# A change to a kernel

A Trainium2 kernel in raw Bass. Each change is traced through the code before it is run; then its result is given, and at the end why.

## The inputs

From the reference program:

~~~python
kernel_name = 'mk_flamingo_gated_d1_seqx_r4_4a5adc'
~~~

The reference program's inputs, by name, type and shape:

~~~text
x: float32 [32, 128, 1024]
ctx_4096: float32 [32, 128, 1024]
g_xattn: float32 [1]
g_ffn: float32 [1]
L0_xattn_Wq: float32 [1024, 1024]
L0_xattn_bq: float32 [1024]
L0_xattn_Wk: float32 [1024, 256]
L0_xattn_bk: float32 [256]
L0_xattn_Wv: float32 [1024, 256]
L0_xattn_bv: float32 [256]
L0_xattn_Wo: float32 [1024, 1024]
L0_xattn_bo: float32 [1024]
L0_ffn_weight: float32 [1024, 1024]
L0_ffn_bias: float32 [1024]
L0_ffn_lora_A: float32 [3, 16, 1024]
L0_ffn_lora_B: float32 [3, 1024, 16]
L0_ffn_lora_start_indices: int32 [4]
~~~

## The kernel

This version passes the check below. Parts that the changes do not touch are left out, as marked.

~~~python
from contextlib import ExitStack
import concourse.bass as bass
from concourse import mybir
F32 = mybir.dt.float32
F32R = mybir.dt.float32r
I32 = mybir.dt.int32
ALU = mybir.AluOpType
ACT = mybir.ActivationFunctionType
AX_X = mybir.AxisListType.X
P = 128
BATCHES = 32
PAIRS = BATCHES // 2
EMBED = 1024
KC = EMBED // P
NUM_KV = 8
GROUPS = 4
DH = 32
KVD = NUM_KV * DH
HALF = EMBED // 2
UNITS = 8
SCALE = float(DH) ** -0.5
EPS = 1e-5
ADAPTERS = 3
RANK = 16
LR = ADAPTERS * RANK
LO_ROW = 64
STACK = LO_ROW + LR
DMA = 16
HOMES = 188 * 1024
TERMS = 3
GROUP_MM = KC * TERMS
PAIR_GROUPS = 12
FIRST_Q = 4
Q_STACK_TERMS = (0, 0, 1)
K_STACK_TERMS = (0, 1, 0)
S_ROWS = 3 * DH
class Step:
    def __init__(self, offset, loop=0, per=1):
        self.n = loop * per + offset
        self.offset, self.loop, self.per = offset, loop, per
    def __add__(self, k):
        return Step(self.offset + k, self.loop, self.per)
    def const(self):
        return isinstance(self.n, int)
    def within(self, count):
        return not self.const() or 0 <= self.n < count
    def at(self, n):
        return self.const() and self.n == n
    def slot(self, k):
        return self.n % k if self.const() else self.offset % k
    def uses(self, k):
        return self.n // k if self.const() else self.loop * (self.per // k) + self.offset // k
def need(engine, semaphore, count):
    if not isinstance(count, int) or count > 0:
        engine.wait_ge(semaphore, count)
def unit_of(a, s):
    return (a, s) if s >= 0 else (a + (-1), s + UNITS)
def flat(t):
    return t.rearrange("p a b -> p (a b)") if len(t.shape) == 3 else t.rearrange("p a b c -> p (a b c)")
def wide_k(t):
    return t.rearrange("p (k n) -> p k n", k=2)
class Memory:
    def __init__(self, nc, ctx):
        def sb(name, shape, dt=F32):
            return ctx.enter_context(nc.sbuf_tensor(name, shape, dt))
        def sem(name):
            return ctx.enter_context(nc.semaphore(name))
        def pair(name, shape, dt=F32):
            return [sb(f"{name}{i}", shape, dt) for i in range(2)]
        def hi_lo(name, shape):
            return [sb(f"{name}_{t}", shape, F32R) for t in ("hi", "lo")]
        self.sem = sem
        start, size = nc.bump_sbuf(HOMES)
        def home(name, shape, dt, offset):
            assert 0 <= offset < size - start
            return nc.alloc_sbuf_tensor_at(name, shape, dt, offset=start + offset)
        KB = 1024
        self.wide = [home(f"wide_{t}", [P, KC, EMBED], F32R, (60 + 32 * i) * KB) for i, t in enumerate(("hi", "lo"))]
        self.wkv = [home(f"wkv_{t}", [P, KC, 2 * KVD], F32R, (124 + 16 * i) * KB) for i, t in enumerate(("hi", "lo"))]
        wide_raw, wkv_raw = home("wide_raw", [P, KC, EMBED], F32, 92 * KB), home("wkv_raw", [P, KC, 2 * KVD], F32, 140 * KB)
        self.wide_raw, self.wkv_raw = wide_raw, wkv_raw
        self.wos = [[t[:, :, :] for t in self.wkv], [t[:, :, 0:HALF] for t in self.wide]]
        self.q_stack = [home(f"q_stack{i}", [P, 4, KC, P], F32R, (156 + 16 * i) * KB) for i in range(2)]
        self.wf_raw = [wide_raw[:, :, HALF:EMBED], home("wf_right_raw", [P, KC, HALF], F32, 172 * KB)[:, :, :]]
        self.wo_raw = [wkv_raw[:, :, :], wide_raw[:, :, 0:HALF]]
        self.wfs = [[t[:, :, HALF:EMBED] for t in self.wide],
                    [t[:, :, :, :].rearrange("p j c q -> p (j c q)").rearrange("p (k n) -> p k n", k=KC)
                     for t in self.q_stack]]
        self.cT_raw = home("cT_raw", [P, KC, 2, P], F32, 8 * KB)
        self.lb_raw = home("lb_raw", [STACK, EMBED], F32, 28 * KB)
        self.cT, self.xT = ([home(f"{n}_{t}", [P, KC, 2, P], F32R, (at + 8 * i) * KB) for i, t in enumerate(("hi", "lo"))]
                            for n, at in (("cT", 0), ("xT", 16)))
        self.probs = [home(f"probs{i}", [P, GROUPS, P], F32, 2 * i * KB) for i in range(4)]
        self.probsT = [home(f"probsT{i}", [P, GROUPS, P], F32, (8 + 2 * i) * KB) for i in range(4)]
        self.x1_out = [home(f"x1_out{i}", [P, EMBED], F32, (16 + 4 * i) * KB) for i in range(2)]
        x2T_even = [home(f"x2T_{t}", [P, KC, P], F32R, 4 * i * KB) for i, t in enumerate(("hi", "lo"))]
        self.x2_full = [home(f"x2_full{i}", [P, KC, P], F32, (8 + 4 * i) * KB) for i in range(2)]
        self.out_sb = self.x1_out
        self.lb_hi, self.lb_lo = (home(f"lb_{t}", [STACK, EMBED], F32R, (24 + 4 * i) * KB) for i, t in enumerate(("hi", "lo")))
        self.x_nat = [home(f"x_nat{i}", [P, EMBED], F32, (32 + 4 * i) * KB) for i in range(2)]
        self.atT = [home(f"atT_{t}", [P, KC, P], F32R, (32 + 4 * i) * KB) for i, t in enumerate(("hi", "lo"))]
        self.x2T = [x2T_even, self.atT]
        self.k_stack = [home(f"k_stack{i}", [P, 4, 2, P], F32R, (40 + 4 * i) * KB) for i in range(2)]
        self.k_out = [home(f"k_out_{t}", [P, 2, 2, P], F32R, (44 + 2 * i) * KB) for i, t in enumerate(("hi", "lo"))]
        self.ones = home("ones", [P, P], F32, 40 * KB)
        self.diagonals = [home(f"diagonals{i}", [P, 2, P], F32, (41 + i) * KB) for i in range(2)]
        self.raw_x = [home(f"raw_x{i}", [P, EMBED], F32, (48 + 4 * i) * KB) for i in range(2)]
        self.x1 = [home(f"x1_{i}", [P, EMBED], F32, (40 + 4 * i) * KB) for i in range(4)]
        self.bo_row = home("bo_row", [P, EMBED], F32, 56 * KB)
        self.x2_row = home("x2_row", [P, EMBED], F32, 56 * KB)
        self.q_ring = [[sb(f"q_ring{i}_{t}", [P, 2, 2, P], F32R) for t in ("hi", "lo")] for i in range(2)]
        self.v_out = sb("v_out", [P, 2, KVD])
        self.moments = pair("moments", [P, P, 2])
        self.values = pair("values", [P, KVD])
        self.la = sb("la", [P, KC, LR])
        self.uT = sb("uT", [STACK, P], F32R)
        self.u_odd = sb("u_odd", [LR, P])
        self.bq_col = sb("bq_col", [P, KC])
        self.bk_col = sb("bk_col", [P, 2])
        self.bv_row = sb("bv_row", [P, KVD])
        self.gates = sb("gates", [P, 2])
        self.tanhs = sb("tanhs", [P, 2])
        self.mask = sb("mask", [P, BATCHES])
        self.row_f = sb("row_f", [P, 1])
        self.ident = sb("ident", [P, P])
        self.minus_half = sb("minus_half", [P, 1])
        self.row_max, self.neg_max, self.row_sum, self.inv_sum = (
            sb(n, [P, UNITS, GROUPS]) for n in ("row_max", "neg_max", "row_sum", "inv_sum"))
        self.stats = pair("stats", [P, 2, 6])
        self.mean_var = pair("mean_var", [P, 2])
        self.var_eps = pair("var_eps", [P, 1])
        self.rstd = sb("rstd", [P, 1])
        self.starts_i, self.starts_f = sb("starts_i", [P, ADAPTERS + 1], I32), sb("starts_f", [P, ADAPTERS + 1])
        self.batch_i, self.batch_f = sb("batch_i", [P, BATCHES], I32), sb("batch_f", [P, BATCHES])
        self.begun = sb("begun", [P, BATCHES])
        self.row_i, self.row_step, self.begun_at = sb("row_i", [P, 1], I32), sb("row_step", [P, 1]), sb("begun_at", [P, 1])
        bank = [ctx.enter_context(nc.psum_tensor(f"bank{i}", [P, HALF], F32)) for i in range(8)]
        self.p_ps = bank[4:8]
        self.score_ps, self.turn_ps, self.at_ps, self.o_ps = bank[0:2], bank[2:4], bank[4], bank[5:7]
        self.f_ps, self.u_ps = bank[0:2], [bank[4], bank[7]]
        self.spread_ps = bank[0:2]
        self.moments_dram = nc.dram_tensor("moments_d", (BATCHES, P, 2), F32).ap()
        self.q_dram = nc.dram_tensor("queries", (PAIRS, 2, P, 2, EMBED), F32).ap()
        self.k_dram = nc.dram_tensor("keys", (PAIRS, 2, P, 2, KVD), F32).ap()
        self.v_dram = nc.dram_tensor("values_d", (PAIRS, P, 2, KVD), F32).ap()
        self.x1_dram = nc.dram_tensor("attended", (BATCHES, P, EMBED), F32).ap()
class Signals:
    def __init__(self, sem):
        def two(name):
            return [sem(f"{name}{i}") for i in range(2)]
        self.c_loaded, self.xt_loaded, self.x_nat_loaded = two("c_loaded"), two("xt_loaded"), two("x_nat_loaded")
        self.w_loaded = [sem(f"w_loaded{i}") for i in range(16)]
        self.w_hi, self.w_lo = sem("w_hi"), [sem("w_lo_by_dve"), sem("w_lo_by_pool")]
        self.moments_stored, self.moments_loaded = two("moments_stored"), two("moments_loaded")
        self.ones_ready, self.diagonals_ready, self.spread = sem("ones_ready"), sem("diagonals_ready"), sem("spread")
        self.c_hi, self.c_lo, self.x_hi, self.x_lo = (sem(n) for n in ("c_hi", "c_lo", "x_hi", "x_lo"))
        self.projected, self.p_hi, self.drained = sem("projected"), sem("p_hi"), sem("drained")
        self.q_stored, self.k_stored, self.v_stored = two("q_stored"), sem("k_stored"), sem("v_stored")
        self.stats_ready, self.mean_ready, self.var_ready, self.rstd_ready = (
            sem(n) for n in ("stats_ready", "mean_ready", "var_ready", "rstd_ready"))
        self.x_centred, self.xn_ready = sem("x_centred"), sem("xn_ready")
        self.starts_loaded, self.batch_ready, self.mask_steps = sem("starts_loaded"), sem("batch_ready"), sem("mask_steps")
        self.bq_loaded, self.bk_loaded, self.bv_loaded = sem("bq_loaded"), sem("bk_loaded"), sem("bv_loaded")
        self.gates_loaded, self.gates_ready = sem("gates_loaded"), sem("gates_ready")
        self.bo_loaded, self.bo_scaled = sem("bo_loaded"), sem("bo_scaled")
        self.ident_zeroed, self.ident_ready = sem("ident_zeroed"), sem("ident_ready")
        self.wo_loaded = [sem(f"wo_loaded{i}") for i in range(8)]
        self.wo_hi, self.wo_lo = sem("wo_hi"), [sem("wo_lo_by_dve"), sem("wo_lo_by_pool")]
        self.qk_loaded, self.v_loaded, self.x_in_loaded = two("qk_loaded"), two("v_loaded"), two("x_in_loaded")
        self.scored, self.row_max_ready, self.neg_max_ready = sem("scored"), sem("row_max_ready"), sem("neg_max_ready")
        self.exp_done, self.inv_ready, self.probs_ready = sem("exp_done"), sem("inv_ready"), sem("probs_ready")
        self.probs_turned, self.probsT_ready = sem("probs_turned"), [sem("probsT_by_act"), sem("probsT_by_dve")]
        self.values_summed, self.at_hi, self.at_lo = sem("values_summed"), sem("at_hi"), sem("at_lo")
        self.x_biased, self.o_done, self.x1_ready = sem("x_biased"), sem("o_done"), sem("x1_ready")
        self.x1_stored = two("x1_stored")
        self.wf_loaded = [sem(f"wf_loaded{i}") for i in range(8)]
        self.wf_hi, self.wf_lo = sem("wf_hi"), [sem("wf_lo_by_dve"), sem("wf_lo_by_pool")]
        self.la_loaded = sem("la_loaded")
        self.lb_zeroed, self.lb_loaded, self.lb_hi, self.lb_lo = (
            sem(n) for n in ("lb_zeroed", "lb_loaded", "lb_hi_ready", "lb_lo_ready"))
        self.ones_set = sem("ones_set")
        self.x1_loaded = [sem(f"x1_loaded{i}") for i in range(4)]
        self.stats2, self.mean2, self.var2, self.rstd2, self.x2_ready = (
            sem(n) for n in ("stats2_ready", "mean2_ready", "var2_ready", "rstd2_ready", "x2_ready"))
        self.x2_turned, self.x2_hi, self.x2_full, self.x2_lo = (
# ... lines 186 to 189 left out
def q_slot(kv):
    return kv // 2 % 2, kv // 4
def by_turns(sems, w):
    return sems[w % 2], w // 2 + 1
def projection_loop(engine, slot):
    def body(i):
        for s in range(PAIR_GROUPS):
            slot(i, s)
    body(Step(0))
    with engine.Fori(0, PAIRS - 3) as loop:
        body(Step(1, loop))
    body(Step(PAIRS - 2))
    for s in range(FIRST_Q):
        slot(Step(PAIRS - 1), s)
def attention_loop(engine, body):
    body(Step(0))
    body(Step(1))
    with engine.Fori(0, 14) as loop:
        body(Step(2, loop, 2))
        body(Step(3, loop, 2))
    for n in range(30, BATCHES + 1):
        body(Step(n))
def feed_forward_loop(engine, body):
    body(Step(0))
    with engine.Fori(0, 7) as loop:
        for k in range(1, 5):
            body(Step(k, loop, 4))
    for n in range(29, BATCHES + 1):
        body(Step(n))
def wf_low(sems, w):
    return (sems[1], w // 2 - 1) if w in (5, 7) else (sems[0], w + 1 if w < 4 else w // 2 + 3)
LAST = Step(PAIRS - 1)
ALL_GROUPS = PAIRS * PAIR_GROUPS
KEYS_AND_VALUES_DONE = ALL_GROUPS - PAIR_GROUPS + FIRST_Q
def w_piece(m, w):
    k = 2 * (w % 4)
    if w < 8:
        return [t[:, k:k + 2, w // 4 * KVD:(w // 4 + 1) * KVD] for t in m.wkv + [m.wkv_raw]]
    return [t[:, k:k + 2, (w // 4 - 2) * HALF:(w // 4 - 1) * HALF] for t in m.wide + [m.wide_raw]]
def wo_piece(m, w):
    k = 2 * (w % 4)
    return [t[:, k:k + 2, :] for t in m.wos[w // 4] + [m.wo_raw[w // 4]]]
def wf_piece(m, w):
    k = 2 * (w % 4)
    return [t[:, k:k + 2, :] for t in m.wfs[w // 4] + [m.wf_raw[w // 4]]]
def sync_program(nc, sp, m, g, args):
    wk_v, wv_v, wq_v, wo_v, wf_v = (args[n].rearrange("(k p) n -> p k n", p=P) for n in ("wk", "wv", "wq", "wo", "w_t"))
    def load_c(i, b):
        if not i.within(PAIRS):
            return
        src = args["ctx"][i.n * 2 + b]
        need(sp, g.projected, i.n * PAIR_GROUPS - PAIR_GROUPS + FIRST_Q)
        sp.dma_start(m.cT_raw[:, :, b, :], src.rearrange("p (k t) -> p k t", k=KC)).then_inc(g.c_loaded[b], DMA)
    def load_xt(i, b):
        if not i.within(PAIRS):
            return
        src = args["x_t"][i.n * 2 + b]
        need(sp, g.x_lo, i.n * 2 - 1 + b)
        sp.dma_start(m.raw_x[b][:, :], src).then_inc(g.xt_loaded[b], DMA)
    def load_x_nat(i, b):
        if not i.within(PAIRS):
            return
        src = args["x"][i.n * 2 + b]
        need(sp, g.stats_ready, i.n * 4 - 2 + 2 * b)
        sp.dma_start(m.x_nat[b][:, :], src).then_inc(g.x_nat_loaded[b], DMA)
    def store_moments(i, b):
        if not i.within(PAIRS):
            return
        dst = m.moments_dram[i.n * 2 + b]
        need(sp, g.rstd_ready, i.n * 2 + b + 1)
        sp.dma_start(dst, m.mean_var[b][:, :]).then_inc(g.moments_stored[b], DMA)
    def spread_moments(i, b):
        if not i.within(PAIRS):
            return
        src = m.moments_dram[i.n * 2 + b]
        need(sp, g.moments_stored[b], i.n * DMA)
        sp.dma_start(m.moments[b][:, :, :], src.partition_broadcast(P)).then_inc(
            g.moments_loaded[b], DMA)
    def store_q(i, cp):
        if not i.within(PAIRS):
            return
        dst = [m.q_dram[i.n, t, :, :, cp * 2 * P:(cp + 1) * 2 * P] for t in range(2)]
        need(sp, g.drained, i.n * PAIR_GROUPS + FIRST_Q + 2 * cp + 2)
        for t in range(2):
            sp.dma_start(dst[t],
                         m.q_ring[cp % 2][t][:, :, :, :].rearrange("p b c q -> p b (c q)").bitcast(F32)).then_inc(
                             g.q_stored[cp % 2], DMA)
    def store_k(i):
        dst = [m.k_dram[i.n, t] for t in range(2)]
        need(sp, g.drained, i.n * PAIR_GROUPS + 2)
        for t in range(2):
            sp.dma_start(dst[t], m.k_out[t][:, :, :, :].rearrange("p b h q -> p b (h q)").bitcast(F32)).then_inc(
                g.k_stored, DMA)
    def store_v(i):
        dst = m.v_dram[i.n]
        need(sp, g.drained, i.n * PAIR_GROUPS + 4)
        sp.dma_start(dst, m.v_out[:, :, :]).then_inc(g.v_stored, DMA)
    def load_w(w):
        k = 2 * (w % 4)
        src = (wk_v[:, k:k + 2, :], wv_v[:, k:k + 2, :], wq_v[:, k:k + 2, 0:HALF], wq_v[:, k:k + 2, HALF:])[w // 4]
        sp.dma_start(w_piece(m, w)[2], src).then_inc(g.w_loaded[w], DMA)
    def load_wo(h):
        sp.wait_ge(g.projected, KEYS_AND_VALUES_DONE + 4 * h)
        for w in range(4 * h, 4 * h + 4):
            k = 2 * (w % 4)
            sp.dma_start(wo_piece(m, w)[2], wo_v[:, k:k + 2, h * HALF:(h + 1) * HALF]).then_inc(
                g.wo_loaded[w], DMA)
    def load_wf(h):
        for w in range(4 * h, 4 * h + 4):
            k = 2 * (w % 4)
            sp.dma_start(wf_piece(m, w)[2], wf_v[:, k:k + 2, h * HALF:(h + 1) * HALF]).then_inc(
                g.wf_loaded[w], DMA)
# ... lines 302 to 327 left out
    def load_q_stack(b):
# ... lines 329 to 335 left out
        need(sp, g.scored, b.n * UNITS - UNITS)
        for row, t in enumerate(Q_STACK_TERMS):
            sp.dma_start(m.q_stack[par][row * DH:(row + 1) * DH, :, :, :].rearrange("p j c q -> p j (c q)").bitcast(F32),
                         src[t].rearrange("(j d) n -> d j n", d=DH)).then_inc(
                             g.qk_loaded[par], DMA)
    def load_k_stack(b):
        if not b.within(BATCHES):
            return
        par = b.slot(2)
        src = [m.k_dram[b.uses(2), t, :, par, :] for t in range(2)]
        for row, t in enumerate(K_STACK_TERMS):
            sp.dma_start(m.k_stack[par][row * DH:(row + 1) * DH, :, :, :].rearrange("p r h q -> p r (h q)").bitcast(F32),
                         src[t].rearrange("(r d) n -> d r n", d=DH)).then_inc(
                             g.qk_loaded[par], DMA)
    def load_values(b):
        if not b.within(BATCHES):
            return
        par = b.slot(2)
        src = m.v_dram[b.uses(2), :, par, :]
        need(sp, g.values_summed, b.n * 2 - 2)
        sp.dma_start(m.values[par][:, :], src).then_inc(g.v_loaded[par], DMA)
    def load_x_in(b):
        if not b.within(BATCHES):
            return
        par = b.slot(2)
        need(sp, g.x1_ready, b.n * 2 - 2)
        sp.dma_start(m.raw_x[par][:, :], args["x"][b.n]).then_inc(g.x_in_loaded[par], DMA)
    def store_x1(b):
        if not b.within(BATCHES):
            return
        par = b.slot(2)
        need(sp, g.x1_ready, b.n * 2 + 2)
        sp.dma_start(m.x1_dram[b.n], m.x1_out[par][:, :]).then_inc(g.x1_stored[par], DMA)
    def load_x1(b):
        if not b.within(BATCHES):
            return
        if b.const() and b.n < 4:
            stored = b.uses(2) * DMA + DMA
            need(sp, (g.scored, g.x1_ready)[b.n // 2], ((BATCHES - 1 + b.n) * UNITS, (BATCHES - 3 + b.n) * 2)[b.n // 2])
        else:
            stored = BATCHES // 2 * DMA
            need(sp, g.out_ready, b.n * 2 - 6)
        sp.wait_ge(g.x1_stored[b.slot(2)], stored)
        sp.dma_start(m.x1[b.slot(4)][:, :], m.x1_dram[b.n]).then_inc(g.x1_loaded[b.slot(4)], DMA)
    def attention(a):
# ... lines 381 to 403 left out
        if a.at(BATCHES - 2):
            sp.wait_ge(g.lb_zeroed, 1)
            for rows, src in ((slice(0, LR), args["lora_b_t"]), (slice(LR, LR + 1), args["bias"].unsqueeze(0)),
                              (slice(LO_ROW, STACK), args["lora_b_t"])):
                sp.dma_start(m.lb_raw[rows, :], src).then_inc(g.lb_loaded, DMA)
            load_wf(0)
        if a.at(BATCHES - 1):
# ... lines 411 to 420 left out
    def store_out(b):
        if not b.within(BATCHES):
            return
        need(sp, g.out_ready, b.n * 2 + 2)
        sp.dma_start(args["out"][b.n], m.out_sb[b.slot(2)][:, :]).then_inc(g.out_stored[b.slot(2)], DMA)
    def feed_forward(i):
        store_out(i + (-1))
        load_x1(i + 3)
# ... lines 429 to 463 left out
def tensor_program(nc, pe, m, g):
    def project(i, group, first, n):
        bank = m.p_ps[group % 4]
        for r in range(first, first + n):
# ... lines 468 to 482 left out
            else:
                out = bank[:, 0:2 * P]
                weights = m.wide[term % 2][:, k, (group - FIRST_Q) * P:(group - FIRST_Q + 1) * P]
                data = m.xT[term // 2][:, k].rearrange("p b t -> p (b t)")
            mm = nc.tensor.matmul(out, weights, data, start=(r == 0), stop=(r == GROUP_MM - 1))
        if first + n == GROUP_MM:
            mm.then_inc(g.projected, 1)
    def scores(b, s):
# ... lines 491 to 497 left out
        for j in range(GROUPS):
            mm = nc.tensor.matmul(m.score_ps[s % 2][:, j * P:(j + 1) * P],
                                  m.q_stack[par][0:S_ROWS, j, s, :],
                                  m.k_stack[par][0:S_ROWS, r, half, :], start=True, stop=True)
        mm.then_inc(g.scored, 1)
    def turn_probs(b, s):
        if not b.within(BATCHES):
            return
        need(pe, g.probs_ready, b.n * UNITS + s + 1)
        need(pe, g.probsT_ready[s % 2], b.n * 4 + s // 2)
        for j in range(GROUPS):
            mm = nc.tensor.transpose(m.turn_ps[s % 2][:, j * P:(j + 1) * P], m.probs[s % 4][:, j, :], m.ident[:, :])
        mm.then_inc(g.probs_turned, 1)
    def sum_values(b, half):
# ... lines 512 to 521 left out
        for r in range(4):
            kv = 4 * half + r
            mm = nc.tensor.matmul(m.at_ps[r * DH:(r + 1) * DH, :], m.values[par][:, kv * DH:(kv + 1) * DH],
                                  flat(m.probsT[r][:, :, :]), start=True, stop=True)
        mm.then_inc(g.values_summed, 1)
    def out_projection(b, first, n):
        if not b.within(BATCHES):
            return
        for q in range(first, first + n):
# ... lines 531 to 533 left out
            if r == 0:
                need(pe, g.at_lo, b.n * 2 + half + 1)
                if half == 0:
                    need(pe, g.x1_ready, b.n * 2 + h - 1)
            if b.at(0) and r % (2 * TERMS) == 0:
                pe.wait_ge(*by_turns(g.wo_lo, 4 * h + k // 2))
                if q == 0:
                    pe.wait_ge(g.drained, ALL_GROUPS)
            mm = nc.tensor.matmul(m.o_ps[h][:, :], m.atT[term // 2][:, k, :], m.wos[h][term % 2][:, k, :],
                                  start=(half == 0 and r == 0), stop=(half == 1 and r == GROUP_MM // 2 - 1))
            if half == 1 and r == GROUP_MM // 2 - 1:
                mm.then_inc(g.o_done, 1)
    def fill(a, s, part):
        if a.at(0):
            project(LAST, FIRST_Q + s, 12 * part, 12)
        else:
            out_projection(a + (-1), 6 * s + 3 * part, 3)
    def attention(a):
        for s in range(UNITS):
            scores(a, s)
            fill(a, s, 0)
            if s == 6:
                sum_values(a, 0)
            if s == 2:
                sum_values(a + (-1), 1)
            turn_probs(*unit_of(a, s - 2))
            if a.at(BATCHES) and s == 5:
                turn_x2(Step(0))
            fill(a, s, 1)
    def turn_x2(b):
        if not b.within(BATCHES):
            return
        need(pe, g.x2_ready, b.n + 1)
        for f in range(2):
            if b.at(0):
                pe.wait_ge(g.probsT_ready[f], BATCHES * 4)
            need(pe, g.x2_lo, b.n * 2 + f - 1)
            for c in range(4):
                k = 4 * f + c
                mm = nc.tensor.transpose(m.turn_ps[f][:, c * P:(c + 1) * P], m.x2_row[:, k * P:(k + 1) * P], m.ident[:, :])
            mm.then_inc(g.x2_turned, 1)
    def lora_down(b):
        if not b.within(BATCHES):
            return
        if b.at(0):
            pe.wait_ge(g.la_loaded, DMA)
            pe.wait_ge(g.at_lo, 2 * BATCHES)
        need(pe, g.x2_full, b.n * 2 + 2)
        need(pe, g.u_lo, b.n)
        for k in range(KC):
            row = LO_ROW * (k % 2)
            mm = nc.tensor.matmul(m.u_ps[k % 2][row:row + LR, 0:P], m.la[:, k, :], m.x2_full[b.slot(2)][:, k, :],
                                  start=(k < 2), stop=(k >= KC - 2))
        mm.then_inc(g.u_done, 1)
    def feed(b, h):
        if not b.within(BATCHES):
            return
        if b.at(0):
            pe.wait_ge(g.exp_done, BATCHES * UNITS)
        need(pe, g.x2_lo, b.n * 2 + 2)
        need(pe, g.out_ready, b.n * 2 + h - 1)
        x2T = m.x2T[b.slot(2)]
        for r in range(GROUP_MM):
            k, term = divmod(r, TERMS)
            if b.at(0) and r % (2 * TERMS) == 0:
                pe.wait_ge(*wf_low(g.wf_lo, 4 * h + k // 2))
            nc.tensor.matmul(m.f_ps[h][:, :], x2T[term // 2][:, k, :], m.wfs[h][term % 2][:, k, :],
                             start=(r == 0), stop=False)
        if b.at(0):
            pe.wait_ge(g.lb_lo, 1)
        need(pe, g.u_lo, b.n + 1)
        cols = slice(h * HALF, (h + 1) * HALF)
        nc.tensor.matmul(m.f_ps[h][:, :], m.uT[:, :], m.lb_hi[:, cols], start=False, stop=False)
        nc.tensor.matmul(m.f_ps[h][:, :], m.uT[0:LR + 1, :], m.lb_lo[0:LR + 1, cols], start=False,
                         stop=True).then_inc(g.f_done, 1)
    def feed_forward(i):
        lora_down(i)
        feed(i, 0)
        turn_x2(i + 1)
        feed(i, 1)
    def spread_moments(b):
        if b == 0:
            pe.wait_ge(g.ones_ready, 1)
        pe.wait_ge(g.diagonals_ready, 2 * b + 2)
        nc.tensor.matmul(m.spread_ps[b][:, 0:2 * P], m.ones[:, :], m.diagonals[b][:, :, :].rearrange("p s t -> p (s t)"),
                         start=True, stop=True).then_inc(g.spread, 1)
    def projection(i, s):
        if i.at(0) and s in (2, 3):
            spread_moments(s - 2)
        project(i, s, 0, GROUP_MM)
    pe.wait_ge(g.ident_ready, 1)
    projection_loop(pe, projection)
    attention_loop(pe, attention)
    feed_forward_loop(pe, feed_forward)
def scalar_program(nc, act, m, g):
    def split_w(w):
        hi, _, raw = w_piece(m, w)
        act.wait_ge(g.w_loaded[w], DMA)
        nc.scalar.activation(hi, raw, ACT.Copy).then_inc(g.w_hi, 1)
    def split_wo(w):
        hi, _, raw = wo_piece(m, w)
        act.wait_ge(g.wo_loaded[w], DMA)
        nc.scalar.activation(hi, raw, ACT.Copy).then_inc(g.wo_hi, 1)
    def split_wf(w):
        hi, _, raw = wf_piece(m, w)
        act.wait_ge(g.wf_loaded[w], DMA)
        if w == 0:
            act.wait_ge(g.projected, ALL_GROUPS)
        nc.scalar.activation(hi, raw, ACT.Copy).then_inc(g.wf_hi, 1)
    def context_high(i, b):
        if not i.within(PAIRS):
            return
        need(act, g.c_loaded[b], i.n * DMA + DMA)
        need(act, g.projected, i.n * PAIR_GROUPS - PAIR_GROUPS + FIRST_Q)
        nc.scalar.activation(m.cT[0][:, :, b, :], m.cT_raw[:, :, b, :], ACT.Copy).then_inc(g.c_hi, 1)
    def x_high(i, b):
        need(act, g.xn_ready, i.n * 2 + b + 1)
        need(act, g.projected, i.n * PAIR_GROUPS)
        nc.scalar.activation(m.xT[0][:, :, b, :], m.raw_x[b][:, :].rearrange("p (k t) -> p k t", k=KC),
                             ACT.Copy).then_inc(g.x_hi, 1)
    def drain_high(i, group):
        if not i.within(PAIRS) or 2 <= group < FIRST_Q:
            return
        need(act, g.projected, i.n * PAIR_GROUPS + group + 1)
        ps = m.p_ps[group % 4][:, 0:2 * P].rearrange("p (b t) -> p b t", b=2)
        if group < 2:
            if i.at(0) and group == 0:
                act.wait_ge(g.bk_loaded, DMA)
            need(act, g.k_stored, i.n * 2 * DMA)
            out, bias = m.k_out[0][:, :, group, :], m.bk_col[:, group:group + 1]
        else:
            kv = group - FIRST_Q
            if i.at(0) and kv == 0:
                act.wait_ge(g.bq_loaded, DMA)
            slot, use = q_slot(kv)
            need(act, g.q_stored[slot], (i.n * 2 + use) * 2 * DMA)
            out, bias = m.q_ring[slot][0][:, :, kv % 2, :], m.bq_col[:, kv:kv + 1]
        nc.scalar.activation(out, ps, ACT.Identity, bias=bias).then_inc(g.p_hi, 1)
    def projection(i, s):
        if s == 0:
            drain_high(i + (-1), PAIR_GROUPS - 1)
            if not i.at(0):
                x_high(i, 0)
                x_high(i, 1)
        elif not (i.at(0) and s <= 2):
            drain_high(i, s - 1)
        if s == 6:
            context_high(i + 1, 0)
        if s == 7:
            context_high(i + 1, 1)
    def exponentials(b, s):
        if not b.within(BATCHES):
            return
        if b.at(0) and s == 0:
            act.wait_ge(g.projected, KEYS_AND_VALUES_DONE)
        need(act, g.neg_max_ready, b.n * UNITS + s + 1)
        need(act, g.probs_turned, b.n * UNITS + s - 3)
        for j in range(GROUPS):
            ins = nc.scalar.activation(m.probs[s % 4][:, j, :], m.score_ps[s % 2][:, j * P:(j + 1) * P],
                                       ACT.Exp, bias=m.neg_max[:, s, j:j + 1], scale=SCALE,
                                       accum_out=m.row_sum[:, s, j:j + 1])
        ins.then_inc(g.exp_done, 1)
    def copy_probsT(b, s):
        if not b.within(BATCHES) or s % 2:
            return
        need(act, g.probs_turned, b.n * UNITS + s + 1)
        need(act, g.values_summed, b.n * 2 - 1 + s // 4)
        nc.scalar.activation(flat(m.probsT[s % 4][:, :, :]), m.turn_ps[s % 2][:, :], ACT.Copy).then_inc(g.probsT_ready[0], 1)
    def at_high(b, half):
        if not b.within(BATCHES):
            return
        need(act, g.values_summed, b.n * 2 + half + 1)
        need(act, g.o_done, b.n * 2 - 2 + half)
        nc.scalar.activation(flat(m.atT[0][:, 4 * half:4 * half + 4, :]), m.at_ps[:, :], ACT.Copy).then_inc(g.at_hi, 1)
    def attention(a):
        for s in range(UNITS):
# ... lines 710 to 723 left out
            if a.at(BATCHES - 1):
                if s == 2:
                    act.wait_ge(g.lb_loaded, 3 * DMA)
                    nc.scalar.activation(m.lb_hi[:, :], m.lb_raw[:, :], ACT.Copy).then_inc(g.lb_hi, 1)
                if s >= 4:
                    split_wf(s - 4)
# ... lines 730 to 734 left out
    def high_x2(b):
        if not b.within(BATCHES):
            return
        need(act, g.f_done, b.n * 2 - 2)
        need(act, g.u_done, b.n - 1)
        for f in range(2):
            need(act, g.x2_turned, b.n * 2 + f + 1)
            part = slice(4 * f, 4 * f + 4)
            nc.scalar.activation(flat(m.x2T[b.slot(2)][0][:, part, :]), m.turn_ps[f][:, :], ACT.Copy).then_inc(g.x2_hi, 1)
            nc.scalar.activation(flat(m.x2_full[b.slot(2)][:, part, :]), m.turn_ps[f][:, :],
                                 ACT.Copy).then_inc(g.x2_full, 1)
# ... lines 746 to 762 left out
def vector_program(nc, dve, m, g):
    def low_of(piece, sems, count):
        hi, lo, raw = piece
        nc.vector.tensor_tensor(lo, raw, hi, ALU.subtract).then_inc(sems[0], 1)
    def split_w(w):
        dve.wait_ge(g.w_hi, w + 1)
        low_of(w_piece(m, w), g.w_lo, w)
    def split_wo(w):
        dve.wait_ge(g.wo_hi, w + 1)
        low_of(wo_piece(m, w), g.wo_lo, w)
    def split_wf(w):
        dve.wait_ge(g.wf_hi, w + 1)
        low_of(wf_piece(m, w), g.wf_lo, w)
    def x_low(i, b):
        need(dve, g.x_hi, i.n * 2 + b + 1)
        nc.vector.tensor_tensor(m.xT[1][:, :, b, :], m.raw_x[b][:, :].rearrange("p (k t) -> p k t", k=KC),
                                m.xT[0][:, :, b, :], ALU.subtract).then_inc(g.x_lo, 1)
    def drain_low(i, group):
# ... lines 781 to 791 left out
        if group < 2:
            need(dve, g.p_hi, i.n * 10 + group + 1)
            hi, lo = (t[:, :, group, :] for t in m.k_out)
            bias = m.bk_col[:, group:group + 1]
        else:
            kv = group - FIRST_Q
            need(dve, g.p_hi, i.n * 10 + kv + 3)
            hi, lo = (t[:, :, kv % 2, :] for t in m.q_ring[q_slot(kv)[0]])
            bias = m.bq_col[:, kv:kv + 1]
        nc.vector.scalar_tensor_tensor(out=lo, in0=ps, scalar=bias, in1=hi, op0=ALU.add,
                                       op1=ALU.subtract).then_inc(g.drained, 1)
    def row_stats(i, b):
        if not i.within(PAIRS):
            return
        need(dve, g.x_nat_loaded[b], i.n * DMA + DMA)
        for h in range(2):
            nc.vector.bn_stats(m.stats[b][:, h, :], m.x_nat[b][:, h * HALF:(h + 1) * HALF]).then_inc(g.stats_ready, 1)
    def before_variance(i, b):
        if i.within(PAIRS):
            need(dve, g.stats_ready, i.n * 4 + 2 * b + 2)
            need(dve, g.moments_stored[b], i.n * DMA - DMA)
    def variance(i, b):
        if not i.within(PAIRS):
            return
        nc.vector.bn_aggr(m.mean_var[b][:, :], flat(m.stats[b][:, :, :])).then_inc(g.mean_ready, 1)
        need(dve, g.mean_ready, i.n * 2 + b + 1)
        nc.vector.tensor_scalar(m.var_eps[b][:, :], m.mean_var[b][:, 1:2], EPS, None, ALU.add).then_inc(g.var_ready, 1)
    def centre(i, b):
        if not i.within(PAIRS):
            return
        need(dve, g.xt_loaded[b], i.n * DMA + DMA)
        if i.at(0):
            dve.wait_ge(g.spread, b + 1)
        else:
            need(dve, g.moments_loaded[b], i.n * DMA)
        t = m.raw_x[b][:, :].rearrange("p (k t) -> p k t", k=KC)
        mean = m.spread_ps[b][:, 0:P] if i.at(0) else m.moments[b][:, :, 0]
        mean = mean.unsqueeze(1).broadcast_to([P, KC, P])
        nc.vector.tensor_tensor(t, t, mean, ALU.subtract).then_inc(g.x_centred, 1)
    def scale(i, b):
        if not i.within(PAIRS):
            return
        need(dve, g.x_centred, i.n * 2 + b + 1)
        t = m.raw_x[b][:, :].rearrange("p (k t) -> p k t", k=KC)
        rstd = m.spread_ps[b][:, P:2 * P] if i.at(0) else m.moments[b][:, :, 1]
        rstd = rstd.unsqueeze(1).broadcast_to([P, KC, P])
        nc.vector.tensor_tensor(t, t, rstd, ALU.mult).then_inc(g.xn_ready, 1)
    def projection(i, s):
        if s == 0:
            drain_low(i + (-1), PAIR_GROUPS - 1)
        if s in (0, 1) and not i.at(0):
            x_low(i, s)
        if s in (9, 10):
            before_variance(i + 2, s - 9)
        if s > (2 if i.at(0) else 0):
            drain_low(i, s - 1)
        if i.at(0) and s in (3, 4):
            split_w(6 + 2 * s)
        if s in (4, 6):
            centre(i + 1, s // 2 - 2)
        if s in (5, 7):
            scale(i + 1, s // 2 - 2)
        if s == 8:
            row_stats(i + 2, 0)
        if s == 9:
            variance(i + 2, 0)
            row_stats(i + 2, 1)
        if s == 10:
            variance(i + 2, 1)
        if i.at(0) and s == 11:
            adapter_masks()
    def adapter_masks():
        dve.wait_ge(g.starts_loaded, DMA)
        dve.wait_ge(g.batch_ready, 2)
        nc.vector.tensor_copy(m.starts_f[:, :], m.starts_i[:, :]).then_inc(g.mask_steps, 1)
        nc.vector.tensor_copy(m.batch_f[:, :], m.batch_i[:, :]).then_inc(g.mask_steps, 1)
        nc.vector.tensor_copy(m.row_f[:, :], m.row_i[:, :]).then_inc(g.mask_steps, 1)
        dve.wait_ge(g.mask_steps, 3)
        nc.vector.tensor_scalar(m.begun[:, :], m.batch_f[:, :], m.starts_f[:, 0:1], None, ALU.is_ge).then_inc(g.mask_steps, 1)
        for k in range(1, ADAPTERS + 1):
            dve.wait_ge(g.mask_steps, 3 + k)
            nc.vector.scalar_tensor_tensor(out=m.begun[:, :], in0=m.batch_f[:, :], scalar=m.starts_f[:, k:k + 1],
                                           in1=m.begun[:, :], op0=ALU.is_ge, op1=ALU.add).then_inc(g.mask_steps, 1)
        dve.wait_ge(g.mask_steps, 4 + ADAPTERS)
        nc.vector.tensor_scalar(m.begun_at[:, :], m.row_f[:, :], float(RANK), 2.0, ALU.is_ge, ALU.add).then_inc(g.mask_steps, 1)
        steps = 5 + ADAPTERS
        for at_row, by in ((2 * RANK, 1.0), (LO_ROW, -2.0), (LO_ROW + RANK, 1.0), (LO_ROW + 2 * RANK, 1.0)):
            dve.wait_ge(g.mask_steps, steps)
            nc.vector.tensor_scalar(m.row_step[:, :], m.row_f[:, :], float(at_row), by, ALU.is_ge,
                                    ALU.mult).then_inc(g.mask_steps, 1)
            dve.wait_ge(g.mask_steps, steps + 1)
            nc.vector.tensor_tensor(m.begun_at[:, :], m.begun_at[:, :], m.row_step[:, :], ALU.add).then_inc(g.mask_steps, 1)
            steps += 2
        dve.wait_ge(g.mask_steps, steps)
        nc.vector.tensor_scalar(m.mask[:, :], m.begun[:, :], float(ADAPTERS + 1), m.begun_at[:, 0:1], ALU.min,
                                ALU.is_equal).then_inc(g.mask_steps, 1)
        nc.vector.tensor_scalar(m.uT[LO_ROW // 2:LO_ROW, :],
                                m.row_f[LO_ROW // 2:LO_ROW, 0:1].broadcast_to([LO_ROW // 2, P]), float(LR), None,
                                ALU.is_equal).then_inc(g.ones_set, 1)
        dve.wait_ge(g.mask_steps, steps + 1)
        dve.wait_ge(g.ones_set, 1)
    def maxima(b, s):
        if not b.within(BATCHES):
            return
        need(dve, g.scored, b.n * UNITS + s + 1)
        nc.vector.tensor_reduce(m.row_max[:, s, :], m.score_ps[s % 2][:, :].rearrange("p (g k) -> p g k", g=GROUPS),
                                AX_X, ALU.max).then_inc(g.row_max_ready, 1)
        need(dve, g.row_max_ready, b.n * UNITS + s + 1)
        nc.vector.tensor_scalar(m.neg_max[:, s, :], m.row_max[:, s, :], -SCALE, None, ALU.mult).then_inc(g.neg_max_ready, 1)
    def inverse_sums(b, s):
        if not b.within(BATCHES):
            return
        need(dve, g.exp_done, b.n * UNITS + s + 1)
        nc.vector.reciprocal(m.inv_sum[:, s, :], m.row_sum[:, s, :]).then_inc(g.inv_ready, 1)
    def copy_probsT(b, s):
        if not b.within(BATCHES) or s % 2 == 0:
            return
        need(dve, g.probs_turned, b.n * UNITS + s + 1)
        need(dve, g.values_summed, b.n * 2 - 1 + s // 4)
        nc.vector.tensor_copy(flat(m.probsT[s % 4][:, :, :]), m.turn_ps[s % 2][:, :]).then_inc(g.probsT_ready[1], 1)
    def at_low(b, half):
        if not b.within(BATCHES):
            return
        need(dve, g.at_hi, b.n * 2 + half + 1)
        hi, lo = (flat(t[:, 4 * half:4 * half + 4, :]) for t in m.atT)
        nc.vector.tensor_tensor(lo, m.at_ps[:, :], hi, ALU.subtract).then_inc(g.at_lo, 1)
    def attended(b, h):
        if not b.within(BATCHES):
            return
        par = b.slot(2)
        cols = slice(h * HALF, (h + 1) * HALF)
        need(dve, g.o_done, b.n * 2 + h + 1)
        need(dve, g.x_biased, b.n + 1)
        need(dve, g.x1_stored[par], b.uses(2) * DMA)
        nc.vector.scalar_tensor_tensor(out=m.x1_out[par][:, cols], in0=m.o_ps[h][:, :], scalar=m.tanhs[:, 0:1],
                                       in1=m.raw_x[par][:, cols], op0=ALU.mult, op1=ALU.add).then_inc(g.x1_ready, 1)
    def attention(a):
        for s in range(UNITS):
            maxima(a, s)
            inverse_sums(*unit_of(a, s - 1))
            if s == 0:
                attended(a + (-2), 1)
            if s == 6:
                attended(a + (-1), 0)
                at_low(a, 0)
            if s == 2:
                at_low(a + (-1), 1)
            copy_probsT(*unit_of(a, s - 2))
            if a.at(0):
                drain_low(LAST, FIRST_Q + s - 1)
                if s in (3, 5, 7):
                    split_wo(s - 3)
                if s == 1:
                    dve.wait_ge(g.gates_ready, 1)
                    dve.wait_ge(g.bo_loaded, DMA)
                    nc.vector.tensor_scalar(m.bo_row[:, :], m.bo_row[:, :], m.tanhs[:, 0:1], None,
                                            ALU.mult).then_inc(g.bo_scaled, 1)
            if a.at(1):
                if s == 0:
                    drain_low(LAST, PAIR_GROUPS - 1)
                if s == 1:
                    split_wo(6)
            if a.at(BATCHES - 1):
                if s == 3:
                    dve.wait_ge(g.lb_hi, 1)
                    nc.vector.tensor_tensor(m.lb_lo[0:LR + 1, :], m.lb_raw[0:LR + 1, :], m.lb_hi[0:LR + 1, :],
                                            ALU.subtract).then_inc(g.lb_lo, 1)
                    dve.wait_ge(g.lb_lo, 1)
                if s >= 4:
                    split_wf(s - 4)
            if a.at(BATCHES):
                if s == 1:
                    row_stats2(Step(0))
                    before_norm(Step(0))
                    norm(Step(0))
                if s == 4:
                    split_wf(4)
                if s == 6:
                    low_x2(Step(0))
                    split_wf(6)
                if s == 7:
                    row_stats2(Step(1))
                    before_norm(Step(1))
                    norm(Step(1))
                    attended(Step(BATCHES - 1), 1)
    def row_stats2(b):
        if not b.within(BATCHES):
            return
        if b.at(0):
            dve.wait_ge(g.x_biased, BATCHES)
        x1 = m.x1[b.slot(4)][:, :]
        need(dve, g.x1_loaded[b.slot(4)], b.uses(4) * DMA + DMA)
        for h in range(2):
            nc.vector.bn_stats(m.stats[0][:, h, :], x1[:, h * HALF:(h + 1) * HALF]).then_inc(g.stats2, 1)
    def before_norm(b):
        if b.within(BATCHES):
            need(dve, g.stats2, b.n * 2 + 2)
    def norm(b):
        if not b.within(BATCHES):
            return
        x1 = m.x1[b.slot(4)][:, :]
        nc.vector.bn_aggr(m.mean_var[0][:, :], flat(m.stats[0][:, :, :])).then_inc(g.mean2, 1)
        need(dve, g.mean2, b.n + 1)
        nc.vector.tensor_scalar(m.var_eps[0][:, :], m.mean_var[0][:, 1:2], EPS, None, ALU.add).then_inc(g.var2, 1)
        need(dve, g.rstd2, b.n + 1)
        need(dve, g.x2_turned, b.n * 2)
        nc.vector.tensor_scalar(m.x2_row[:, :], x1, m.mean_var[0][:, 0:1], m.rstd[:, 0:1],
                                ALU.subtract, ALU.mult).then_inc(g.x2_ready, 1)
    def outputs(b, h):
        if not b.within(BATCHES):
            return
        par = b.slot(2)
        cols = slice(h * HALF, (h + 1) * HALF)
        need(dve, g.f_done, b.n * 2 + h + 1)
        if b.const() and b.n < 2:
            dve.wait_ge(g.x1_stored[par], BATCHES // 2 * DMA)
        need(dve, g.out_stored[par], b.uses(2) * DMA)
        nc.vector.scalar_tensor_tensor(out=m.out_sb[par][:, cols], in0=m.f_ps[h][:, :], scalar=m.tanhs[:, 1:2],
                                       in1=m.x1[b.slot(4)][:, cols], op0=ALU.mult, op1=ALU.add).then_inc(g.out_ready, 1)
    def low_x2(b):
        if not b.within(BATCHES):
            return
        for f in range(2):
            need(dve, g.x2_full, b.n * 2 + f + 1)
            hi, lo = (flat(t[:, 4 * f:4 * f + 4, :]) for t in m.x2T[b.slot(2)])
            nc.vector.tensor_tensor(lo, m.turn_ps[f][:, :], hi, ALU.subtract).then_inc(g.x2_lo, 1)
    def split_u(b):
        if not b.within(BATCHES):
            return
        u_sum = m.u_ps[0][0:LR, P:2 * P]
        need(dve, g.u_done, b.n + 1)
        nc.vector.tensor_scalar(m.u_odd[:, :], m.u_ps[1][LO_ROW:STACK, 0:P], m.mask[LO_ROW:STACK, bass.ds(b.n, 1)], None,
                                ALU.mult).then_inc(g.u_odd, 1)
        need(dve, g.u_odd, b.n + 1)
        nc.vector.scalar_tensor_tensor(out=u_sum, in0=m.u_ps[0][0:LR, 0:P], scalar=m.mask[0:LR, bass.ds(b.n, 1)],
                                       in1=m.u_odd[:, :], op0=ALU.mult, op1=ALU.add).then_inc(g.u_sum, 1)
        need(dve, g.u_sum, b.n + 1)
        need(dve, g.f_done, b.n * 2)
        nc.vector.tensor_copy(m.uT[0:LR, :], u_sum).then_inc(g.u_hi, 1)
        need(dve, g.u_hi, b.n + 1)
        nc.vector.tensor_tensor(m.uT[LO_ROW:STACK, :], u_sum, m.uT[0:LR, :], ALU.subtract).then_inc(g.u_lo, 1)
    def feed_forward(i):
        outputs(i + (-1), 1)
        split_u(i)
        row_stats2(i + 2)
        outputs(i, 0)
        before_norm(i + 2)
        low_x2(i + 1)
        norm(i + 2)
# ... lines 1041 to 1051 left out
    for b in range(2):
        dve.wait_ge(g.rstd_ready, b + 1)
        for k in range(2):
            nc.vector.tensor_scalar(m.diagonals[b][:, k, :], m.ident[:, :], m.mean_var[b][:, k:k + 1], None,
                                    ALU.mult).then_inc(g.diagonals_ready, 1)
    for w in (4, 6):
        split_w(w)
# ... lines 1059 to 1076 left out
def gpsimd_program(nc, pool, m, g):
    def low_of(piece, sems):
        hi, lo, raw = piece
        nc.gpsimd.tensor_tensor(lo, raw, hi, ALU.subtract).then_inc(sems[1], 1)
    def split_w(w):
        pool.wait_ge(g.w_hi, w + 1)
        low_of(w_piece(m, w), g.w_lo)
    def split_wo(w):
        pool.wait_ge(g.wo_hi, w + 1)
        low_of(wo_piece(m, w), g.wo_lo)
    def split_wf(w):
        pool.wait_ge(g.wf_hi, w + 1)
        low_of(wf_piece(m, w), g.wf_lo)
    def context_low(i, b):
        if not i.within(PAIRS):
            return
        need(pool, g.c_hi, i.n * 2 + b + 1)
        nc.gpsimd.tensor_tensor(m.cT[1][:, :, b, :], m.cT_raw[:, :, b, :], m.cT[0][:, :, b, :], ALU.subtract).then_inc(g.c_lo, 1)
    def inverse_std(i, b):
        if not i.within(PAIRS):
            return
        need(pool, g.var_ready, i.n * 2 + b + 1)
        nc.gpsimd.tensor_tensor(m.mean_var[b][:, 1:2], m.var_eps[b][:, :], m.minus_half[:, :],
                                ALU.pow).then_inc(g.rstd_ready, 1)
    def projection(i, s):
        if s == 0 and i.at(0):
            for w in (13, 15):
                split_w(w)
        if s in (6, 7):
            context_low(i + 1, s - 6)
        if s in (9, 10):
            inverse_std(i + 2, s - 9)
    def divide(b, s):
        if not b.within(BATCHES):
            return
        need(pool, g.inv_ready, b.n * UNITS + s + 1)
        nc.gpsimd.tensor_tensor(m.probs[s % 4][:, :, :], m.probs[s % 4][:, :, :],
                                m.inv_sum[:, s, :].unsqueeze(2).broadcast_to([P, GROUPS, P]),
                                ALU.mult).then_inc(g.probs_ready, 1)
    def bias_x(b):
        if not b.within(BATCHES):
            return
        if b.at(0):
            pool.wait_ge(g.bo_scaled, 1)
        need(pool, g.x_in_loaded[b.slot(2)], b.uses(2) * DMA + DMA)
        t = m.raw_x[b.slot(2)][:, :]
        nc.gpsimd.tensor_tensor(t, t, m.bo_row[:, :], ALU.add).then_inc(g.x_biased, 1)
    def attention(a):
        for s in range(UNITS):
# ... lines 1126 to 1132 left out
            if a.at(BATCHES - 2) and s == 1:
                pool.wait_ge(g.projected, ALL_GROUPS)
                nc.gpsimd.memset(m.lb_raw[:, :], 0.0).then_inc(g.lb_zeroed, 1)
            if a.at(BATCHES):
                if s == 1:
# ... lines 1138 to 1142 left out
    def inverse_std2(b):
        if not b.within(BATCHES):
            return
        need(pool, g.var2, b.n + 1)
        need(pool, g.x2_ready, b.n)
        nc.gpsimd.tensor_tensor(m.rstd[:, :], m.var_eps[0][:, :], m.minus_half[:, :], ALU.pow).then_inc(g.rstd2, 1)
# ... lines 1149 to 1168 left out
def build_program(nc, x, x_t, ctx_in, g_xattn, g_ffn, wq, bq, wk, bk, wv, bv, wo, bo, w_t, bias, lora_a_t, lora_b_t,
# ... lines 1170 to 1172 left out
    with ExitStack() as ctx:
# ... lines 1174 to 1177 left out
        def _(sp):
            sync_program(nc, sp, m, g, args)
        @block.tensor
        def _(pe):
            tensor_program(nc, pe, m, g)
        @block.scalar
        def _(act):
            scalar_program(nc, act, m, g)
        @block.vector
        def _(dve):
            vector_program(nc, dve, m, g)
        @block.gpsimd
        def _(pool):
            gpsimd_program(nc, pool, m, g)
def kernel(x, ctx_4096, g_xattn, g_ffn, L0_xattn_Wq, L0_xattn_bq, L0_xattn_Wk, L0_xattn_bk, L0_xattn_Wv,
# ... lines 1193 to 1196 left out
    from concourse.bass_utils import run_bass_kernel_spmd
    nc = bacc.Bacc("TRN2", target_bir_lowering=False, num_devices=1)
    lora_b = np.asarray(L0_ffn_lora_B)
    wo = np.asarray(L0_xattn_Wo).reshape(2, 4, GROUPS, DH, EMBED)
    ins = {
        "x": x, "x_t": x, "ctx": ctx_4096, "g_xattn": g_xattn, "g_ffn": g_ffn,
        "wq": L0_xattn_Wq, "bq": L0_xattn_bq, "wk": L0_xattn_Wk, "bk": L0_xattn_bk,
        "wv": L0_xattn_Wv, "bv": L0_xattn_bv, "wo": wo.transpose(0, 2, 1, 3, 4).reshape(EMBED, EMBED), "bo": L0_xattn_bo,
        "w_t": np.asarray(L0_ffn_weight).T, "bias": L0_ffn_bias,
        "lora_a_t": np.asarray(L0_ffn_lora_A).reshape(-1, EMBED).T,
        "lora_b_t": lora_b.transpose(0, 2, 1).reshape(-1, EMBED),
        "starts": L0_ffn_lora_start_indices,
    }
    for name, a in (("ctx", ctx_4096), ("x_t", x)):
        ins[name] = np.asarray(a).reshape(BATCHES, P, KC, P).transpose(0, 3, 2, 1).reshape(BATCHES, P, EMBED)
    arrays, args = {}, []
    for name, a in ins.items():
        a = np.ascontiguousarray(a)
        arrays[f"in_{name}"] = a
        args.append(nc.dram_tensor(f"in_{name}", a.shape, mybir.dt.from_np(a.dtype), kind="ExternalInput").ap())
    args.append(nc.dram_tensor("out_x", (BATCHES, P, EMBED), F32, kind="ExternalOutput").ap())
# ... lines 1218 to 1221 left out
~~~

## The check

Each version is built for the chip and then run in the instruction-level simulator with its race detector on. The run must end, and the outputs must be finite and agree with the reference within bounds. A version can fail by a data race, a semaphore race, a deadlock, NaN or inf, wrong values, a read of memory that it has not written, or a refusal by the build. The simulator fills memory that was never written with NaN and refuses most reads of bytes that still belong to an earlier tile.

## Change 1, to the kernel above

~~~diff
--- before.py
+++ after.py
@@ -87,7 +87,7 @@
                     [t[:, :, :, :].rearrange("p j c q -> p (j c q)").rearrange("p (k n) -> p k n", k=KC)
                      for t in self.q_stack]]
         self.cT_raw = home("cT_raw", [P, KC, 2, P], F32, 8 * KB)
-        self.lb_raw = home("lb_raw", [STACK, EMBED], F32, 28 * KB)
+        self.lb_raw = home("lb_raw", [P, EMBED], F32, 28 * KB)
         self.cT, self.xT = ([home(f"{n}_{t}", [P, KC, 2, P], F32R, (at + 8 * i) * KB) for i, t in enumerate(("hi", "lo"))]
                             for n, at in (("cT", 0), ("xT", 16)))
         self.probs = [home(f"probs{i}", [P, GROUPS, P], F32, 2 * i * KB) for i in range(4)]
@@ -96,7 +96,7 @@
         x2T_even = [home(f"x2T_{t}", [P, KC, P], F32R, 4 * i * KB) for i, t in enumerate(("hi", "lo"))]
         self.x2_full = [home(f"x2_full{i}", [P, KC, P], F32, (8 + 4 * i) * KB) for i in range(2)]
         self.out_sb = self.x1_out
-        self.lb_hi, self.lb_lo = (home(f"lb_{t}", [STACK, EMBED], F32R, (24 + 4 * i) * KB) for i, t in enumerate(("hi", "lo")))
+        self.lb_hi, self.lb_lo = (home(f"lb_{t}", [P, EMBED], F32R, (24 + 4 * i) * KB) for i, t in enumerate(("hi", "lo")))
         self.x_nat = [home(f"x_nat{i}", [P, EMBED], F32, (32 + 4 * i) * KB) for i in range(2)]
         self.atT = [home(f"atT_{t}", [P, KC, P], F32R, (32 + 4 * i) * KB) for i, t in enumerate(("hi", "lo"))]
         self.x2T = [x2T_even, self.atT]
@@ -113,7 +113,7 @@
         self.moments = pair("moments", [P, P, 2])
         self.values = pair("values", [P, KVD])
         self.la = sb("la", [P, KC, LR])
-        self.uT = sb("uT", [STACK, P], F32R)
+        self.uT = sb("uT", [P, P], F32R)
         self.u_odd = sb("u_odd", [LR, P])
         self.bq_col = sb("bq_col", [P, KC])
         self.bk_col = sb("bk_col", [P, 2])
@@ -600,11 +600,11 @@
             nc.tensor.matmul(m.f_ps[h][:, :], x2T[term // 2][:, k, :], m.wfs[h][term % 2][:, k, :],
                              start=(r == 0), stop=False)
         if b.at(0):
-            pe.wait_ge(g.lb_lo, 1)
+            pe.wait_ge(g.lb_lo, 2)
         need(pe, g.u_lo, b.n + 1)
         cols = slice(h * HALF, (h + 1) * HALF)
         nc.tensor.matmul(m.f_ps[h][:, :], m.uT[:, :], m.lb_hi[:, cols], start=False, stop=False)
-        nc.tensor.matmul(m.f_ps[h][:, :], m.uT[0:LR + 1, :], m.lb_lo[0:LR + 1, cols], start=False,
+        nc.tensor.matmul(m.f_ps[h][:, :], m.uT[:, :], m.lb_lo[:, cols], start=False,
                          stop=True).then_inc(g.f_done, 1)
     def feed_forward(i):
         lora_down(i)
@@ -885,11 +885,11 @@
         dve.wait_ge(g.mask_steps, steps)
         nc.vector.tensor_scalar(m.mask[:, :], m.begun[:, :], float(ADAPTERS + 1), m.begun_at[:, 0:1], ALU.min,
                                 ALU.is_equal).then_inc(g.mask_steps, 1)
-        nc.vector.tensor_scalar(m.uT[LO_ROW // 2:LO_ROW, :],
-                                m.row_f[LO_ROW // 2:LO_ROW, 0:1].broadcast_to([LO_ROW // 2, P]), float(LR), None,
-                                ALU.is_equal).then_inc(g.ones_set, 1)
+        for rows in (slice(LO_ROW // 2, LO_ROW), slice(3 * LO_ROW // 2, P)):
+            nc.vector.tensor_scalar(m.uT[rows, :], m.row_f[rows, 0:1].broadcast_to([LO_ROW // 2, P]), float(LR), None,
+                                    ALU.is_equal).then_inc(g.ones_set, 1)
         dve.wait_ge(g.mask_steps, steps + 1)
-        dve.wait_ge(g.ones_set, 1)
+        dve.wait_ge(g.ones_set, 2)
     def maxima(b, s):
         if not b.within(BATCHES):
             return
@@ -954,9 +954,11 @@
             if a.at(BATCHES - 1):
                 if s == 3:
                     dve.wait_ge(g.lb_hi, 1)
+                    nc.vector.tensor_scalar(m.lb_lo[:, :], m.lb_raw[:, :], 0.0, None, ALU.mult).then_inc(g.lb_lo, 1)
+                    dve.wait_ge(g.lb_lo, 1)
                     nc.vector.tensor_tensor(m.lb_lo[0:LR + 1, :], m.lb_raw[0:LR + 1, :], m.lb_hi[0:LR + 1, :],
                                             ALU.subtract).then_inc(g.lb_lo, 1)
-                    dve.wait_ge(g.lb_lo, 1)
+                    dve.wait_ge(g.lb_lo, 2)
                 if s >= 4:
                     split_wf(s - 4)
             if a.at(BATCHES):
~~~

### Trace

Step 1. The hunks, in order.
- `lb_raw` grows from 112 (`STACK` = 64 + 48) to 128 partitions, still `EMBED` fp32 per partition at home offset 28 KB.
- `lb_hi` and `lb_lo` grow to 128 partitions, offsets 24 KB and 28 KB.
- `uT` grows to [128, 128] F32R.
- In `feed`, the PE waits `lb_lo` at 2 and the last matmul reads all 128 rows of `uT` and `lb_lo`.
- `adapter_masks` writes `uT` rows 32:64 and 96:128, and waits `ones_set` at 2.
- In the vector `attention` at `a` = 31, `s` = 3, a new `tensor_scalar` writes `lb_lo[:, :]` from `lb_raw[:, :]` times 0.0. It is followed by a wait on `lb_lo` 1, the old subtraction, and a wait on `lb_lo` 2.

Step 2. Space and neighbours of the home buffers. Bytes per partition do not depend on the partition count: `EMBED` × 4 = 4 KB for each `lb_*`, and 512 bytes for `uT`. The homes therefore span 24–28 KB (`lb_hi`) and 28–32 KB (`lb_raw`, `lb_lo`). `xT` is listed as `("xT", 16)` with step 8, so `xT` lo covers 24–32 KB. `x_nat` and `atT` begin at 32 KB. Does the taller `lb_raw` hit live `xT` data in partitions 112–127? The Pool `memset` is preceded by `pool.wait_ge(g.projected, ALL_GROUPS)`, so every projection matmul that reads `xT` is complete. No space limit moves.

Step 3. Are rows 112–127 of the three buffers written before they are read? `nc.gpsimd.memset(m.lb_raw[:, :], 0.0)` follows the new shape and clears 128 rows. The three DMAs wait `lb_zeroed` and fill rows 0:48, 48 and 64:112. ScalarE waits `lb_loaded` at 3 × 16 = 48, then copies all of `lb_raw` into `lb_hi`. Rows 112–127 of `lb_hi` are zeros. That leaves no unwritten row.

Step 4. `uT`. The first trip of the new loop writes rows 32–63 with `row_f == 48.0`, so row 48 becomes 1 and the rest 0. The second trip has `slice(96, 128)`: 32 rows, matching `broadcast_to([32, P])`, all 0. Both operands start in the same quadrant, at 32 and at 96. `row_f` is [P, 1], copied whole from `row_i`, and that copy is covered by the `mask_steps` waits. Per batch, `split_u` writes rows 0:48 and 64:112, over the zeros of 96–111; rows 49–63 and 112–127 stay 0. Could that later write race with the new one? `dve.wait_ge(g.ones_set, 2)` completes both writes first. The counts agree: two increments, one wait for 2. `uT` is fully defined over 128 rows.

Step 5. The semaphore `lb_lo`. The printed code increments it twice, both times on VectorE. The sequence is: wait `lb_hi` 1, scalar multiply (`lb_lo` becomes 1), wait 1, subtract (`lb_lo` becomes 2), wait 2. The PE waits for 2, so it cannot start between the two writes. The wait at 1 also orders the two overlapping VectorE writes. No deadlock arises and ordering is sound.

Step 6. What do those two VectorE instructions compute? `home` places a tensor at `start + offset`. `lb_raw` has offset `28 * KB`. For `lb_lo` the generator uses `(24 + 4 * i) * KB` with `i` = 1, which is 28 KB. Both have 1024 four-byte elements in each of 128 partitions. They are therefore the same bytes under two names, so the passing subtraction worked in place: `lo = raw - hi` over `raw`.

The new instruction is `tensor_scalar(m.lb_lo[:, :], m.lb_raw[:, :], 0.0, None, ALU.mult)`. It reads the raw values and stores zeros over them. All inputs are finite, so each product is zero, not NaN. After `dve.wait_ge(g.lb_lo, 1)`, the subtraction reads `m.lb_raw[0:LR + 1, :]`, which now holds zeros.

Does anything reload `lb_raw` in between? The only printed loads are at `a` = 30, before `lb_hi` was made. So for rows 0–48 the result is 0 − `lb_hi` = −`lb_hi`, instead of the small rounding remainder. Rows 49–127 of `lb_lo` are zero.

Step 7. Follow the values into `feed`. The first extra matmul adds the sum over rows of `uT` × `lb_hi`: rows 0–47 give u_hi × B_hi, row 48 gives 1 × bias_hi, and rows 64–111 give u_lo × B_hi. The second adds `uT` × `lb_lo`: rows 0–47 give −u_hi × B_hi, row 48 gives −bias_hi, and the remaining rows give 0. The sum keeps only u_lo × B_hi, the rounding remainder. The whole LoRA update and the whole bias vanish from `f_ps`. This holds for `b` = 0, a middle batch such as 15, and 31, since `lb_lo` is made once. `outputs` multiplies `f_ps` by `tanhs[:, 1:2]` and adds `x1`, so the loss reaches `out`, scaled by the gate.

Could the loss hide within the bounds? Only if the feed-forward gate is near zero, or the LoRA term and the bias are negligible; the drawn values are not printed.

Step 8. Remaining places. The 128-row matmul multiplies defined zeros in rows 112–127, and its operands start at partition 0 and span 128 on both sides. `f_ps[h]` stays one bank with 512 fp32 columns, and the accumulation flags are unchanged. The in-place `tensor_scalar` uses identical input and output patterns in SBUF, so it has no shifted overlap. ScalarE's reading of `lb_raw` is complete, because VectorE waited `lb_hi`. The left-out lines of `attention` and `__init__` could hold further uses of `ones_set` or `lb_lo`, which cannot be checked here.

Step 9. Weighing. Ordering, coverage and legality hold in the printed lines. One fault is certain on every schedule: the zeroing through `lb_lo` destroys `lb_raw` at the same 28 KB home before the subtraction reads it, so the correction cancels the LoRA term and the bias. The numbers stay finite, no wait is missing, and the bytes count as written. The forecast is a run that ends with outputs that differ from the reference beyond the bounds.

Verdict before the run: it gives wrong values (chance of passing: 4 in 100).

### Result

The version read memory that it had not written, or went out of bounds.

~~~text
RuntimeError: Attempt to read data for sbuf tensor lb_raw_59 (id: 16) accessed memory that's potentially conflicting with
  - lb_lo_79 (line 76, 
~~~

## Trying a fix

Step 6 found this fault: the subtraction reads through lb_raw_59 bytes already overwritten through lb_lo_79, both at 28 KB. The simulator refuses that read rather than returning the predicted wrong values. The message is cut after "line 76,". Subtracting first and zeroing afterwards cures it.

~~~diff
--- before.py
+++ after.py
@@ -955,8 +955,9 @@
                 if s == 3:
                     dve.wait_ge(g.lb_hi, 1)
-                    nc.vector.tensor_scalar(m.lb_lo[:, :], m.lb_raw[:, :], 0.0, None, ALU.mult).then_inc(g.lb_lo, 1)
+                    nc.vector.tensor_tensor(m.lb_lo[:, :], m.lb_raw[:, :], m.lb_hi[:, :],
+                                            ALU.subtract).then_inc(g.lb_lo, 1)
                     dve.wait_ge(g.lb_lo, 1)
-                    nc.vector.tensor_tensor(m.lb_lo[0:LR + 1, :], m.lb_raw[0:LR + 1, :], m.lb_hi[0:LR + 1, :],
-                                            ALU.subtract).then_inc(g.lb_lo, 1)
+                    nc.vector.tensor_scalar(m.lb_lo[LO_ROW:P, :], m.lb_lo[LO_ROW:P, :], 0.0, None,
+                                            ALU.mult).then_inc(g.lb_lo, 1)
                     dve.wait_ge(g.lb_lo, 2)
                 if s >= 4:
~~~

The subtraction is now the last read through `lb_raw`, and it writes all 128 rows of `lb_lo`. Rows 49–63 become 0 − 0, and the second instruction clears rows 64–127 through `lb_lo` itself. The counts stay at 1 and 2, and no space total moves. The remaining risk is a left-out use of `lb_lo` or a second refusal hidden by the first; neither is visible, so a pass is likely. Chance of passing: 90 in 100.

The patched version passed the check.

The run confirms the new order: the version passes in the simulator (it was not run on a chip). The patch cures the fault, because raw values now reach the subtraction. The wait between the two instructions is needed, since both write rows 64–127. No part of the change is given up; the differences in rows 64–111 are computed, then zeroed. No other printed place shows the slip.

## Why change 1 failed

The deciding rule, that the simulator refuses most reads of bytes that still belong to another tile, comes from the stated check and the message. The kernel before the change also writes `lb_lo` over `lb_raw`; there one instruction is both the last reader of `lb_raw` and the first writer of `lb_lo`.

By the code's arithmetic a chip would be harmed (not run): it would store 0 − `lb_hi` in rows 0–48.

The trace in hindsight. The false conclusion in step 9 is "the bytes count as written". It treated the two names as one plain memory and assumed that the read would return zeros, as step 6 did with "which now holds zeros". Step 9's "Ordering, coverage and legality hold in the printed lines" is false for the same reason: the read of `lb_raw` is not legal under this check. The refusal stops the run before any output can be compared, so wrong values cannot be met first; step 9's forecast of "a run that ends" is therefore false too.

Step 3 counted written rows for `lb_raw`, but did not ask, after the new write, under which name those rows were last written.

The values in steps 6 and 7 recount correctly as what plain memory would give.

To carry over. When a change adds a write to a buffer placed at the same offset as another, look for every later read of the written bytes under the other name with no fresh write under that name before it: this simulator refuses most such reads before wrong values are compared, and on plain memory the old data is gone.
